# A change to a kernel

A Trainium2 kernel in raw Bass. Each change is traced through the code before it is run; then its result is given, and at the end why.

## The inputs

From the reference program:

~~~python
kernel_name = 'mk_adj_preln_d1_adj_r2_bc9330'
_drawn_inputs = setup_inputs
def setup_inputs(seed: int=0):
    np.random.seed(seed)
    _w = jnp.asarray
    def _rec_inputs():
        import jax
        import jax.numpy as jnp
        _gk = jax.random.key(seed)
        x = -0.0002928 + 1 * jax.random.normal(jax.random.fold_in(_gk, 1), (64, 128, 256), jnp.float32)
        _a = jax.random.bernoulli(jax.random.fold_in(_gk, 2), 0.125, (64, 128, 128))
        adj = _a.astype(jnp.int32)
        return (x, adj)
    x, adj = _rec_inputs()
    def _L0_gnn_setup():
        import jax, jax.numpy as jnp
        import numpy as np
        L = 3
        D = 256
        B, N = (8, 512)
        EPS = 1e-05
        def layernorm(x, gamma, beta):
            mu = jnp.mean(x, axis=-1, keepdims=True)
            var = jnp.var(x, axis=-1, keepdims=True)
            return (x - mu) * jax.lax.rsqrt(var + EPS) * gamma + beta
        key = jax.random.key(seed)
        ks = jax.random.split(key, 12)
        s = 1.0 / np.sqrt(D)
        node_features = jax.random.normal(ks[0], (B, N, D), dtype=jnp.float32)
        adjacency_matrix = jax.random.randint(ks[1], (B, N, N), 0, 2, dtype=jnp.int32)
        return {'node_features': node_features, 'adjacency_matrix': adjacency_matrix, 'attn_w': jax.random.normal(ks[2], (L, 2 * D), dtype=jnp.float32) * (1.0 / np.sqrt(2 * D)), 'attn_b': jax.random.normal(ks[3], (L,), dtype=jnp.float32) * 0.01, 'W1': jax.random.normal(ks[4], (L, D, 4 * D), dtype=jnp.float32) * s, 'b1': jnp.zeros((L, 4 * D), dtype=jnp.float32), 'W2': jax.random.normal(ks[5], (L, 4 * D, D), dtype=jnp.float32) * (1.0 / np.sqrt(4 * D)), 'b2': jnp.zeros((L, D), dtype=jnp.float32), 'g1': jnp.ones((L, D), dtype=jnp.float32), 'beta1': jnp.zeros((L, D), dtype=jnp.float32), 'g2': jnp.ones((L, D), dtype=jnp.float32), 'beta2': jnp.zeros((L, D), dtype=jnp.float32)}
    _L0_gnn_all = _L0_gnn_setup()
    _L0_gnn_in = {k: v for k, v in _L0_gnn_all.items() if k in ('attn_w', 'attn_b', 'W1', 'b1', 'W2', 'b2', 'g1', 'beta1', 'g2', 'beta2')}
    del _L0_gnn_all
    return {'x': x, 'adj': adj, 'L0_gnn_attn_w': _L0_gnn_in['attn_w'], 'L0_gnn_attn_b': _L0_gnn_in['attn_b'], 'L0_gnn_W1': _L0_gnn_in['W1'], 'L0_gnn_b1': _L0_gnn_in['b1'], 'L0_gnn_W2': _L0_gnn_in['W2'], 'L0_gnn_b2': _L0_gnn_in['b2'], 'L0_gnn_g1': _L0_gnn_in['g1'], 'L0_gnn_beta1': _L0_gnn_in['beta1'], 'L0_gnn_g2': _L0_gnn_in['g2'], 'L0_gnn_beta2': _L0_gnn_in['beta2']}
def setup_inputs(seed=0):
    import zlib
    import numpy as np
    out = dict(_drawn_inputs(seed))
    spreads = {'L0_gnn_b1': (0.0, 0.1),
     'L0_gnn_b2': (0.0, 0.1),
     'L0_gnn_g1': (1.0, 0.2),
     'L0_gnn_beta1': (0.0, 0.1),
     'L0_gnn_g2': (1.0, 0.2),
     'L0_gnn_beta2': (0.0, 0.1)}
    factors = {'L0_gnn_attn_b': 64.0}
    for name, (base, spread) in spreads.items():
        noise = np.random.default_rng([zlib.crc32(name.encode()), seed]).standard_normal(out[name].shape)
        drawn = base * np.exp(spread * noise) if base else spread * noise
        out[name] = jnp.asarray(drawn.astype(out[name].dtype))
    for name, factor in factors.items():
        out[name] = (out[name] * factor).astype(out[name].dtype)
    return out
~~~

## The kernel

This version passes the check below. Parts that the changes do not touch are left out, as marked.

~~~python
from contextlib import ExitStack
import concourse.bass as bass
from concourse import mybir
from concourse.alu_op_type import AluOpType as ALU
ACT = mybir.ActivationFunctionType
AX_X = mybir.AxisListType.X
F32 = mybir.dt.float32
# ... lines 8 to 13 stand in the diff
EPS = 1e-5
SLOPE = 0.2
BIG = 3.0e38
POOL_CHUNKS = (0, 7)
LAG = 2
def gnn_kernel(nc, x, adj, attn_w, attn_b, W1, b1, W2, b2, g1, beta1, g2, beta2, out):
    B, N, D = x.shape
    L, _, HID = W1.shape
    assert N == P and D % P == 0 and HID % P == 0 and B % GPI == 0
    ITEMS = B // GPI
    KD = D // P
    KH = HID // P
    BANKS = GPI * D // 512
    PER = GPI // BANKS
    STEPS = L * ITEMS
    assert KH == 8 and ITEMS % 2 == 0 and BANKS == 2 and KD == 2 and GPI * P == 512
    with ExitStack() as ctx:
        def sb(name, shape, dt=F32):
            return ctx.enter_context(nc.sbuf_tensor(name, shape, dt))
        def ps(name, shape):
            return ctx.enter_context(nc.psum_tensor(name, shape, F32))
# ... lines 35 to 41 stand in the diff
        W2hi = sb("W2hi", [P, KH, D], F32R)
        W2lo = sb("W2lo", [P, KH, D], F32R)
        W1raw = sb("W1raw", [P, KD, HID])
        W2raw = sb("W2raw", [P, KH, D])
        ab = sb("ab", [P, L])
        rows = sb("rows", [P, 2, 7, D])
        b1c = sb("b1c", [P, L, KH])
        g1c = sb("g1c", [P, L, KD])
        be1c = sb("be1c", [P, L, KD])
        ident = sb("ident", [P, P])
        xin = sb("xin", [P, GPI, D])
        adjin = sb("adjin", [P, GPI, P], I32)
        ssc = sb("ssc", [P, 2, GPI])
        t = sb("t", [P, P, GPI])
        e = sb("e", [P, GPI, P])
        eT = sb("eT", [P, GPI, P])
# ... lines 58 to 64 stand in the diff
        G = sb("G", [P, 2, TOK])
        Ghi = [sb(f"Ghi{b}", [P, TOK], F32R) for b in range(4)]
        Glo = [sb(f"Glo{b}", [P, TOK], F32R) for b in range(4)]
        junk = sb("junk", [P, 2, D], BF16)
        st0 = sb("st0", [P, GPI, 6])
        st1 = sb("st1", [P, GPI, 6])
        st2 = sb("st2", [P, GPI, 6])
        mv0 = sb("mv0", [P, GPI, 2])
        mv1 = sb("mv1", [P, GPI, 2])
        mv2 = sb("mv2", [P, GPI, 2])
        ve0 = sb("ve0", [P, GPI])
        ve1 = sb("ve1", [P, GPI])
        ve2 = sb("ve2", [P, GPI])
        rs0 = sb("rs0", [P, GPI])
# ... lines 79 to 82 left out
        nmr1 = sb("nmr1", [P, GPI])
# ... lines 84 to 86 left out
        U = ps("U", [P, 2, 512])
        F = ps("F", [P, 2, BANKS, 512])
        T = ps("T", [P, 2, 512])
# ... lines 90 to 93 left out
        cb_ready = sem("cb_ready")
# ... lines 95 to 101 left out
        w2_ready = sem("w2_ready")
        w1_hi = sem("w1_hi")
        w2_hi = sem("w2_hi")
        in_bn = sem("in_bn")
        in_mv = sem("in_mv")
        in_rs = sem("in_rs")
# ... lines 108 to 114 stand in the diff
        sj_stored = sem("sj_stored")
        sj_loaded = sem("sj_loaded")
        t_ready = sem("t_ready")
        max_steps = sem("max_steps")
        exp_done = sem("exp_done")
        et_ready = sem("et_ready")
# ... lines 121 to 124 left out
        bn1 = sem("bn1")
        mv1_done = sem("mv1_done")
        rs1_steps = sem("rs1_steps")
        n1_done = sem("n1_done")
        ht_psum = sem("ht_psum")
# ... lines 130 to 138 left out
        hres_steps = sem("hres_steps")
        x2_done = sem("x2_done")
# ... lines 141 to 150 left out
        G2, BE2, G1, CB, B2 = 2, 3, 4, 5, 6
        def row(l, j):
            return rows[:, l % 2, j, :]
        def row4(l, j):
            return rows[:, l % 2, j, :].unsqueeze(1).broadcast_to([P, GPI, D])
        sj_dram = nc.dram_tensor("sj_dram", [P, GPI], F32, kind="Internal").ap()
        def steps(engine, body):
            for l in range(L):
                head = 3 if l == 0 else 1
                tail = ITEMS - 5 if l == 0 else ITEMS - 3
# ... lines 161 to 165 left out
                for i in range(tail, ITEMS):
                    body(l, i, i % 2)
        def at(l, i, off):
            n = l * ITEMS + i + off
            if isinstance(n, int) and not 0 <= n < STEPS:
                return None
            return n
        def group(l, i, off):
            return (i + off) % ITEMS if isinstance(i, int) else i + off
        def layer(l, i, off):
            return (l * ITEMS + i + off) // ITEMS if isinstance(i, int) else l
        def input_group(l, i, off):
            return i + off if l == 0 and (not isinstance(i, int) or i + off < ITEMS) else None
        def last_of_layer(l, i):
            return isinstance(i, int) and i == ITEMS - 1 and l < L - 1
        def first_of_layer(l, i):
            return l > 0 and isinstance(i, int) and i == 0
        def after(engine, semaphore, value):
            if not isinstance(value, int) or value > 0:
                engine.wait_ge(semaphore, value)
# ... lines 186 to 192 left out
        def _(sp):
            def load(n):
                if not (isinstance(n, int) and n == 0):
                    sp.wait_ge(x0_done, GPI * n)
                    sp.wait_ge(mask_done, n)
# ... lines 198 to 200 left out
            def load_aw(l, done):
                sp.dma_start(rows[:, l % 2, 0:2, :].rearrange("p a d -> p (a d)"),
                             attn_w[l].partition_broadcast(P)).then_inc(done, 16)
            def load_rows(l, done):
                for j, src in ((G2, g2), (BE2, beta2), (G1, g1), (CB, beta1), (B2, b2)):
# ... lines 206 to 217 left out
            with sp.Fori(2, ITEMS) as n:
# ... lines 219 to 225 left out
            sp.wait_ge(x_done, GPI * ITEMS)
# ... lines 227 to 229 left out
            sp.wait_ge(x0_done, GPI * ITEMS)
            sp.dma_start(xin[:, :, :], x_g[0, :, :, :]).then_inc(s_xin, 16)
            with sp.Fori(0, ITEMS - 1) as g:
# ... lines 233 to 235 left out
            for q in range(0, GPI, 2):
                sp.wait_ge(x_done, GPI * (STEPS - 1) + q + 1)
                sp.dma_start(out_g[ITEMS - 1, :, q, :], xs[:, ITEMS - 1, q, :]).then_inc(s_out, 16)
            sp.wait_ge(s_out, 16 * (ITEMS - 1 + GPI))
        @block.gpsimd
        def _(pool):
            nc.gpsimd.memset(ident[:, :], 0.0).then_inc(s_id, 1)
# ... lines 243 to 246 left out
            nc.gpsimd.affine_select(out=ident[:, :], in_=ident[:, :], compare_op=ALU.not_equal, fill=1.0,
                                    base=0, pattern=[[-1, P]], channel_multiplier=1).then_inc(s_id, 1)
            def rstd(n, mv, mv_done, ve, rs, steps_sem):
                pool.wait_ge(mv_done, GPI * (n + 1))
                nc.gpsimd.tensor_tensor(ve[:, :], mv[:, :, 1], epsc[:, :], ALU.add).then_inc(steps_sem, 1)
                pool.wait_ge(steps_sem, 2 * n + 1)
                nc.gpsimd.tensor_tensor(rs[:, :], ve[:, :], mhalf[:, :], ALU.pow).then_inc(steps_sem, 1)
            def rstd1(n):
                pool.wait_ge(mv1_done, GPI * (n + 1))
                after(pool, n1_done, GPI * n)
                nc.gpsimd.tensor_tensor(ve1[:, :], mv1[:, :, 1], epsc[:, :], ALU.add).then_inc(rs1_steps, 1)
                nc.gpsimd.tensor_tensor(nm1[:, :], mv1[:, :, 0], mone[:, :], ALU.mult).then_inc(rs1_steps, 1)
# ... lines 259 to 261 left out
                nc.gpsimd.tensor_tensor(nmr1[:, :], nm1[:, :], rs1[:, :], ALU.mult).then_inc(rs1_steps, 1)
            def w1_lo(l, c0, c1):
                pool.wait_ge(w1_hi, KH * l + c1)
                cols = slice(c0 * P, c1 * P)
                nc.gpsimd.tensor_tensor(W1lo[:, :, cols], W1raw[:, :, cols], W1hi[:, :, cols].bitcast(F32),
                                        ALU.subtract).then_inc(w1_ready, c1 - c0)
            def w2_lo(l, c0, c1):
                pool.wait_ge(w2_hi, KH * l + c1)
                nc.gpsimd.tensor_tensor(W2lo[:, c0:c1, :], W2raw[:, c0:c1, :], W2hi[:, c0:c1, :].bitcast(F32),
                                        ALU.subtract).then_inc(w2_ready, c1 - c0)
            def split_h(n, p):
                after(pool, u_ready, KH * (n - 1))
                for k in range(KD):
                    pool.wait_ge(h_act, 2 * (KD * n + k) + 2)
# ... lines 276 to 281 left out
            rstd(0, mv0, in_mv, ve0, rs0, in_rs)
            w1_lo(0, 0, KH)
            rstd(1, mv0, in_mv, ve0, rs0, in_rs)
            w2_lo(0, 0, 3)
            rstd1(0)
            rstd(2, mv0, in_mv, ve0, rs0, in_rs)
            split_h(0, 0)
            w2_lo(0, 3, KH)
            rstd(3, mv0, in_mv, ve0, rs0, in_rs)
            def output(n, g):
                pool.wait_ge(x_done, GPI * (n + 1))
                pool.wait_ge(s_xin, 16 * (ITEMS + g + 1))
                nc.gpsimd.tensor_tensor(xs[:, g, :, :], xs[:, g, :, :], xin[:, :, :], ALU.add).then_inc(o_ready, 1)
            def body(l, i, p):
                nxt, prev = at(l, i, 1), at(l, i, -1)
                split_g(at(l, i, 0), 0)
                if nxt is not None:
# ... lines 299 to 308 stand in the diff
            steps(pool, body)
            for b in range(BANKS):
                two = slice(b * PER, (b + 1) * PER)
                pool.wait_ge(mv2_done, GPI * (STEPS - 1) + (b + 1) * PER)
                nc.gpsimd.tensor_tensor(ve2[:, two], mv2[:, two, 1], epsc[:, two], ALU.add).then_inc(rs2_steps, 1)
                pool.wait_ge(rs2_steps, 2 * (STEPS - 1) + 2 * b + 1)
                nc.gpsimd.tensor_tensor(rs2[:, two], ve2[:, two], mhalf[:, two], ALU.pow).then_inc(rs2_steps, 1)
        @block.scalar
        def _(act):
            def features(n):
                act.wait_ge(in_nmr, n + 1)
                for q in range(GPI):
# ... lines 321 to 332 stand in the diff
                nc.scalar.dma_start(sj_dram, sij[:, g, GPI:2 * GPI]).then_inc(sj_stored, 16)
            def load_sj(n):
                act.wait_ge(sj_stored, 16 * (n - 1))
                act.wait_ge(exp_done, GPI * n)
                nc.scalar.dma_start(t[:, :, :].rearrange("p j q -> p (j q)"),
                                    sj_dram.rearrange("j q -> (j q)").partition_broadcast(P)).then_inc(sj_loaded, 16)
            def copy_eT(n):
# ... lines 340 to 349 stand in the diff
                after(act, u_ready, KH * (n - 1))
                for k in range(KD):
                    act.wait_ge(ht_psum, KD * n + k + 1)
                    for dst in (hT, Hhi[p]):
                        nc.scalar.activation(dst[:, k, :], T[:, k, :], ACT.Identity, bias=be1c[:, l, k:k + 1],
                                             scale=g1c[:, l, k:k + 1]).then_inc(h_act, 1)
            def w1_hi_part(l, c0, c1):
                act.wait_ge(s_w1raw, 16 * (l + 1))
                if l:
                    act.wait_ge(u_ready, KH * (ITEMS * l - 1) + c1)
                cols = slice(c0 * P, c1 * P)
                nc.scalar.copy(W1hi[:, :, cols], W1raw[:, :, cols]).then_inc(w1_hi, c1 - c0)
            def w2_hi_part(l, c0, c1):
                act.wait_ge(s_w2raw, 16 * (l + 1))
                if l:
                    act.wait_ge(w2_done, KH * (ITEMS * l - 1) + c1)
                nc.scalar.copy(W2hi[:, c0:c1, :], W2raw[:, c0:c1, :]).then_inc(w2_hi, c1 - c0)
            def gelu(n, l, c):
# ... lines 368 to 370 left out
                    wait_glo(act, n, c - 2)
                elif not isinstance(n, int) or n > 0:
                    wait_glo(act, n - 1, KH + c - 2)
                nc.scalar.activation(G[:, c % 2, :], U[:, c % 2, :], ACT.Gelu, bias=b1c[:, l, c:c + 1]).then_inc(gelu_done, 1)
                after(act, w2_done, m - 3)
# ... lines 376 to 424 stand in the diff
            steps(act, body)
            for q in range(1, GPI, 2):
                act.wait_ge(x_done, GPI * (STEPS - 1) + q + 1)
                nc.scalar.dma_start(out_g[ITEMS - 1, :, q, :], xs[:, ITEMS - 1, q, :]).then_inc(s_out, 16)
        @block.vector
        def _(dve):
            dve.wait_ge(s_id, 5)
            def dots(m, g, l, qs=range(GPI)):
                if l:
                    dve.wait_ge(x_done, GPI * (m - ITEMS + 1))
                if l == 2:
                    dve.wait_ge(s_rows2, 16 * 6)
                for q in qs:
                    if l == 0:
                        dve.wait_ge(x0_done, GPI * m + q + 1)
                    for a in range(2):
                        k = 2 * q + a
                        if k >= 2:
                            dve.wait_ge(dots_done, 2 * GPI * m + k - 1)
                        nc.vector.scalar_tensor_tensor(
                            out=junk[:, k % 2, :], in0=xs[:, g, q, :], scalar=1.0, in1=row(l, a), op0=ALU.mult,
                            op1=ALU.mult, accum_out=sij[:, g, a * GPI + q:a * GPI + q + 1]).then_inc(dots_done, 1)
            def statistics0(n):
                dve.wait_ge(s_xin, 16 * (n + 1))
                for q in range(GPI):
                    nc.vector.bn_stats(st0[:, q, :], xin[:, q, :]).then_inc(in_bn, 1)
            def aggregate0(n):
                for q in range(GPI):
                    nc.vector.bn_aggr(mv0[:, q, :], st0[:, q, :]).then_inc(in_mv, 1)
            def minus_mean(n):
                dve.wait_ge(in_rs, 2 * n + 2)
                nc.vector.scalar_tensor_tensor(out=nmr[:, :], in0=mv0[:, :, 0], scalar=-1.0, in1=rs0[:, :],
                                               op0=ALU.mult, op1=ALU.mult).then_inc(in_nmr, 1)
            def mask(n):
                dve.wait_ge(s_adj, 16 * (n + 1))
                nc.vector.scalar_tensor_tensor(
# ... lines 461 to 509 stand in the diff
            def split_g(n, c):
                m = KH * n + c
                dve.wait_ge(gelu_done, 2 * m + 2)
                nc.vector.tensor_tensor(Glo[c % 4][:, :], G[:, c % 2, :], Ghi[c % 4][:, :].bitcast(F32),
                                        ALU.subtract).then_inc(glo_ready, 1)
# ... lines 515 to 531 stand in the diff
                    nc.vector.bn_stats(st2[:, q, :], f_of(p, q)).then_inc(bn2, 1)
            def aggregate2(n):
                for q in range(GPI):
                    nc.vector.bn_aggr(mv2[:, q, :], st2[:, q, :]).then_inc(mv2_done, 1)
            def centre2(n, g, p, l):
                for q in range(GPI):
                    dve.wait_ge(mv2_done, GPI * n + q + 1)
                    nc.vector.scalar_tensor_tensor(out=xs[:, g, q, :], in0=f_of(p, q), scalar=mv2[:, q, 0:1],
                                                   in1=row(l, G2), op0=ALU.subtract, op1=ALU.mult).then_inc(f_free, 1)
            def finish2(n, g, l):
                dve.wait_ge(rs2_steps, 2 * n + 2)
                for q in range(GPI):
                    dve.wait_ge(f_free, GPI * n + q + 1)
                    nc.vector.scalar_tensor_tensor(out=xs[:, g, q, :], in0=xs[:, g, q, :], scalar=rs2[:, q:q + 1],
                                                   in1=row(l, BE2), op0=ALU.mult, op1=ALU.add).then_inc(x_done, 1)
            def w1_lo(l, c0, c1):
                dve.wait_ge(w1_hi, KH * l + c1)
                cols = slice(c0 * P, c1 * P)
                nc.vector.tensor_tensor(W1lo[:, :, cols], W1raw[:, :, cols], W1hi[:, :, cols].bitcast(F32),
                                        ALU.subtract).then_inc(w1_ready, c1 - c0)
            def w2_lo(l, c0, c1):
                dve.wait_ge(w2_hi, KH * l + c1)
                nc.vector.tensor_tensor(W2lo[:, c0:c1, :], W2raw[:, c0:c1, :], W2hi[:, c0:c1, :].bitcast(F32),
                                        ALU.subtract).then_inc(w2_ready, c1 - c0)
            def input_moments(n):
# ... lines 557 to 666 stand in the diff
            last = STEPS - 1
            dve.wait_ge(s_xin, 16 * 2 * ITEMS)
            nc.vector.tensor_tensor(xin[:, :, :], xin[:, :, :],
                                    row4(L - 1, BE2), ALU.add).then_inc(xb_ready, 1)
            lp = last % 2
            dve.wait_ge(hres_steps, 2 * STEPS)
# ... lines 673 to 679 stand in the diff
                    nc.vector.bn_stats(st2[:, q, :], f_of(lp, q)).then_inc(bn2, 1)
                dve.wait_ge(bn2, GPI * last + (b + 1) * PER)
                for q in range(b * PER, (b + 1) * PER):
                    nc.vector.bn_aggr(mv2[:, q, :], st2[:, q, :]).then_inc(mv2_done, 1)
            dve.wait_ge(xb_ready, 1)
            for b in range(BANKS):
                for q in range(b * PER, (b + 1) * PER):
                    dve.wait_ge(mv2_done, GPI * last + q + 1)
                    nc.vector.scalar_tensor_tensor(out=xs[:, ITEMS - 1, q, :], in0=f_of(lp, q), scalar=mv2[:, q, 0:1],
                                                   in1=row(L - 1, G2), op0=ALU.subtract, op1=ALU.mult).then_inc(f_free, 1)
                dve.wait_ge(rs2_steps, 2 * last + 2 * b + 2)
                for q in range(b * PER, (b + 1) * PER):
                    dve.wait_ge(f_free, GPI * last + q + 1)
                    nc.vector.scalar_tensor_tensor(out=xs[:, ITEMS - 1, q, :], in0=xs[:, ITEMS - 1, q, :],
                                                   scalar=rs2[:, q:q + 1], in1=xin[:, q, :], op0=ALU.mult,
                                                   op1=ALU.add).then_inc(x_done, 1)
        @block.tensor
        def _(pe):
            def sj_rows(n):
                pe.wait_ge(dots_done, 2 * GPI * (n + 1))
                for q in range(GPI):
                    last = nc.tensor.transpose(T[:, 0, q * P:(q + 1) * P],
                                               sij[:, n, GPI + q:GPI + q + 1].to_broadcast([P, P]), ident[:, :])
                last.then_inc(sjb_ready, 1)
            def transpose_e(n):
                pe.wait_ge(exp_done, GPI * (n + 1))
                after(pe, h_act, 2 * KD * n)
                for q in range(GPI):
                    last = nc.tensor.transpose(T[:, 1, q * P:(q + 1) * P], e[:, q, :], ident[:, :])
                last.then_inc(et_ready, 1)
            def aggregate(n, g):
                pe.wait_ge(et_copied, n + 1)
                for q in range(GPI):
                    last = nc.tensor.matmul(T[:, q // PER, (q % PER) * D:(q % PER + 1) * D], eT[:, q, :],
# ... lines 714 to 724 stand in the diff
                if first:
                    pe.wait_ge(w1_ready, KH * l + c + 1)
                if c == 0:
                    pe.wait_ge(h_act, 2 * KD * (n + 1))
                after(pe, gelu_done, 2 * (m - 1))
                cols = slice(c * P, (c + 1) * P)
                pairs = [(w, h, k) for w, h in ((W1hi, Hhi[p]), (W1lo, Hhi[p]), (W1hi, Hlo[p])) for k in range(KD)]
                for at_, (w, h, k) in enumerate(pairs):
                    if c == 0 and h is Hlo[p]:
                        pe.wait_ge(h_lo, KD * n + k + 1)
                    last = nc.tensor.matmul(U[:, c % 2, :], w[:, k, cols], h[:, k, :],
                                            start=(at_ == 0), stop=(at_ == len(pairs) - 1))
                last.then_inc(u_ready, 1)
            def w2(n, p, l, c, first):
# ... lines 739 to 741 left out
                if c == 0:
                    after(pe, f_free, GPI * (n - 1))
                pe.wait_ge(gelu_done, 2 * m + 2)
                wait_glo(pe, n, c)
                for b in range(BANKS):
                    last = w2_bank(p, c, b)
                last.then_inc(w2_done, 1)
            def w2_bank(p, c, b):
                for q in range(b * PER, (b + 1) * PER):
                    toks = slice(q * P, (q + 1) * P)
                    pairs = ((Ghi[c % 4], W2hi), (Ghi[c % 4], W2lo), (Glo[c % 4], W2hi))
                    for at_, (g, w) in enumerate(pairs):
                        d0 = (q % PER) * D
                        last = nc.tensor.matmul(F[:, p, b, d0:d0 + D], g[:, toks], w[:, c, :],
                                                start=(c == 0 and q % PER == 0 and at_ == 0),
                                                stop=(c == KH - 1 and q % PER == PER - 1 and at_ == len(pairs) - 1))
                return last
            pe.wait_ge(s_id, 5)
# ... lines 760 to 783 stand in the diff
                for c in range(KH - LAG, KH):
                    if b == 0:
                        pe.wait_ge(gelu_done, 2 * (KH * last_n + c) + 2)
                        wait_glo(pe, last_n, c)
                    last = w2_bank(last_n % 2, c, b)
                last.then_inc(half_done, 1)
# ... lines 790 to 809 left out
~~~

## The check

Each version is built for the chip and then run in the instruction-level simulator with its race detector on. The run must end, and the outputs must be finite and agree with the reference within bounds. A version can fail by a data race, a semaphore race, a deadlock, NaN or inf, wrong values, a read of memory that it has not written, or a refusal by the build. The simulator fills memory that was never written with NaN and refuses most reads of bytes that still belong to an earlier tile. The race detector takes semaphore waits and drains, with what follows from them, as order. Queue order serves between TensorE's matmuls and transposes, except in the row-tile case below; on another engine it does not order a compute instruction's write after an earlier compute instruction's read, whatever the distance. It also counts as data races, when nothing orders them, two engines on one PSUM bank and 32-partition quadrant, reads included; two matmuls from different row tiles of one tiling mode into one bank and quadrant; and two Pool instructions in which different Q7 cores both read or both write the same 16 partitions, the cores being counted from each operand's start partition. A wait on an engine's compute instruction covers its earlier compute instructions. Most reads of SBUF or PSUM bytes last written under another tensor's name are refused, padding included.

## Change 1, to the kernel above

~~~diff
--- before.py
+++ after.py
@@ -8,6 +8,7 @@
 F32R = mybir.dt.float32r
 BF16 = mybir.dt.bfloat16
 I32 = mybir.dt.int32
+U8 = mybir.dt.uint8
 P = 128
 GPI = 4
 TOK = GPI * P
@@ -35,7 +36,7 @@
         def sem(name):
             return ctx.enter_context(nc.semaphore(name))
         xs = sb("xs", [P, ITEMS, GPI, D])
-        masked = sb("masked", [P, ITEMS, GPI, P], BF16)
+        masked = sb("masked", [P, ITEMS, GPI, P], U8)
         sij = sb("sij", [P, ITEMS, 2 * GPI])
         W1hi = sb("W1hi", [P, KD, HID], F32R)
         W1lo = sb("W1lo", [P, KD, HID], F32R)
@@ -58,7 +59,8 @@
         negm = sb("negm", [P, GPI])
         den = sb("den", [P, GPI])
         rden = sb("rden", [P, GPI])
-        r = [sb(f"r{b}", [P, GPI, D]) for b in range(2)]
+        r = sb("r", [P, GPI, D])
+        hres = [sb(f"hres{b}", [P, GPI, D]) for b in range(2)]
         hT = sb("hT", [P, KD, TOK])
         Hhi = [sb(f"Hhi{b}", [P, KD, TOK], F32R) for b in range(2)]
         Hlo = [sb(f"Hlo{b}", [P, KD, TOK], F32R) for b in range(2)]
@@ -108,7 +110,6 @@
         in_nmr = sem("in_nmr")
         x0_done = sem("x0_done")
         mask_done = sem("mask_done")
-        mask_ready = sem("mask_ready")
         dots_done = sem("dots_done")
         s_copied = sem("s_copied")
         sjb_ready = sem("sjb_ready")
@@ -299,10 +300,10 @@
                     rstd1(nxt)
                 if prev is not None:
                     rstd(prev, mv2, mv2_done, ve2, rs2, rs2_steps)
+                if input_group(l, i, 4) is not None:
+                    rstd(input_group(l, i, 4), mv0, in_mv, ve0, rs0, in_rs)
                 if nxt is not None:
                     split_h(nxt, 1 - p)
-                if input_group(l, i, 4) is not None:
-                    rstd(input_group(l, i, 4), mv0, in_mv, ve0, rs0, in_rs)
                 if prev is not None and layer(l, i, -1) == L - 1:
                     output(prev, group(l, i, -1))
                 split_g(at(l, i, 0), KH - 1)
@@ -321,12 +322,21 @@
                     nc.scalar.activation(xs[:, n, q, :], xin[:, q, :], ACT.Relu, bias=nmr[:, q:q + 1],
                                          scale=rs0[:, q:q + 1]).then_inc(x0_done, 1)
             def exps(n):
-                act.wait_ge(max_steps, 2 * (n + 1))
+                act.wait_ge(max_steps, 3 * (n + 1))
                 after(act, et_ready, n)
                 after(act, rden_ready, n)
                 for q in range(GPI):
                     nc.scalar.activation(e[:, q, :], t[:, :, q], ACT.Exp, bias=negm[:, q:q + 1],
                                          accum_out=den[:, q:q + 1]).then_inc(exp_done, 1)
+            def add_si(n, p):
+                act.wait_ge(s_copied, n + 1)
+                if isinstance(n, int) and n < 2:
+                    act.wait_ge(sjb_ready, n + 1)
+                else:
+                    act.wait_ge(sj_loaded, 16 * (n - 1))
+                for q in range(GPI):
+                    rows_q = T[:, 0, q * P:(q + 1) * P] if isinstance(n, int) and n < 2 else t[:, :, q]
+                    nc.scalar.activation(t[:, :, q], rows_q, ACT.Identity, bias=ssc[:, p, q:q + 1]).then_inc(t_ready, 1)
             def store_sj(n, g):
                 act.wait_ge(dots_done, 2 * GPI * (n + 1))
                 after(act, sj_loaded, 16 * (n - 2))
@@ -340,10 +350,10 @@
                 act.wait_ge(et_ready, n + 1)
                 after(act, agg_ready, BANKS * n)
                 nc.scalar.copy(eT[:, :, :], T[:, 1, :].rearrange("p (q j) -> p q j", q=GPI)).then_inc(et_copied, 1)
-            def normalise1(n, p):
+            def normalise1(n):
                 act.wait_ge(rs1_steps, 4 * n + 4)
                 for q in range(GPI):
-                    nc.scalar.activation(r[p][:, q, :], r[p][:, q, :], ACT.Identity, bias=nmr1[:, q:q + 1],
+                    nc.scalar.activation(r[:, q, :], r[:, q, :], ACT.Identity, bias=nmr1[:, q:q + 1],
                                          scale=rs1[:, q:q + 1]).then_inc(n1_done, 1)
             def affine_h(n, l, p):
                 after(act, h_lo, KD * n)
@@ -376,49 +386,56 @@
                 nc.scalar.activation(Ghi[c % 4][:, :], U[:, c % 2, :], ACT.Gelu, bias=b1c[:, l, c:c + 1]).then_inc(gelu_done, 1)
             features(0)
             w1_hi_part(0, 0, KH)
+            add_si(0, 0)
             exps(0)
             copy_eT(0)
             features(1)
             w2_hi_part(0, 0, KH)
-            normalise1(0, 0)
+            normalise1(0)
             act.wait_ge(s_const2, 16 * CONSTS2)
             affine_h(0, 0, 0)
+            add_si(1, 1)
             features(2)
             exps(1)
             store_sj(2, 2)
+            copy_eT(1)
             load_sj(2)
+            features(3)
+            add_si(2, 0)
             def body(l, i, p):
                 n, nxt, far, last = at(l, i, 0), at(l, i, 1), at(l, i, 2), at(l, i, 3)
                 for c in range(KH):
                     gelu(n, l, c)
-                    if c == 0 and nxt is not None:
-                        copy_eT(nxt)
+                    if c == 0 and far is not None:
+                        exps(far)
                     if c == 1:
-                        if input_group(l, i, 3) is not None:
-                            features(input_group(l, i, 3))
                         if last_of_layer(l, i):
                             w1_hi_part(l + 1, 0, 2)
                         if first_of_layer(l, i):
                             w2_hi_part(l, 4, 5)
-                    if c == 2 and far is not None:
-                        exps(far)
-                    if c == 3:
+                    if c == 2 and nxt is not None:
+                        normalise1(nxt)
+                    if c == 3 and last is not None:
+                        store_sj(last, group(l, i, 3))
+                    if c == 4:
                         if nxt is not None:
-                            normalise1(nxt, 1 - p)
-                    if c == 4:
+                            affine_h(nxt, layer(l, i, 1), 1 - p)
                         if last is not None:
-                            store_sj(last, group(l, i, 3))
+                            load_sj(last)
+                    if c == 5:
+                        if input_group(l, i, 4) is not None:
+                            features(input_group(l, i, 4))
                         if last_of_layer(l, i):
                             w1_hi_part(l + 1, 2, 5)
                         if first_of_layer(l, i):
                             w2_hi_part(l, 5, KH)
-                    if c == 5:
-                        if nxt is not None:
-                            affine_h(nxt, layer(l, i, 1), 1 - p)
+                    if c == 6:
+                        if far is not None:
+                            copy_eT(far)
                         if last is not None:
-                            load_sj(last)
-                    if c == 6 and last_of_layer(l, i):
-                        w1_hi_part(l + 1, 5, 7)
+                            add_si(last, 1 - p)
+                        if last_of_layer(l, i):
+                            w1_hi_part(l + 1, 5, 7)
                     if c == KH - 1 and last_of_layer(l, i):
                         w1_hi_part(l + 1, 7, KH)
                         w2_hi_part(l + 1, 0, 4)
@@ -461,49 +478,39 @@
                     out=masked[:, n, :, :], in0=adjin[:, :, :], scalar=-1.0,
                     in1=ident[:, :].unsqueeze(1).broadcast_to([P, GPI, P]), op0=ALU.mult,
                     op1=ALU.is_ge).then_inc(mask_done, 1)
-            def scale_mask(n):
-                dve.wait_ge(mask_done, n + 1)
-                nc.vector.tensor_scalar(masked[:, n, :, :], masked[:, n, :, :], -BIG, None, ALU.mult).then_inc(mask_ready, 1)
             def copy_s(n, g, p, l):
                 dve.wait_ge(dots_done, 2 * GPI * (n + 1))
                 after(dve, t_ready, GPI * (n - 1))
                 nc.vector.tensor_scalar(ssc[:, p, :], sij[:, g, 0:GPI], ab[:, l:l + 1], None, ALU.add).then_inc(s_copied, 1)
-            def score_sums(n, g, p):
-                dve.wait_ge(s_copied, n + 1)
-                if isinstance(n, int) and n < 2:
-                    dve.wait_ge(sjb_ready, n + 1)
-                    after(dve, exp_done, GPI * n)
-                else:
-                    dve.wait_ge(sj_loaded, 16 * (n - 1))
-                for q in range(GPI):
-                    rows = T[:, 0, q * P:(q + 1) * P] if isinstance(n, int) and n < 2 else t[:, :, q]
-                    nc.vector.scalar_tensor_tensor(
-                        out=t[:, :, q], in0=rows, scalar=ssc[:, p, q:q + 1],
-                        in1=masked[:, g, q, :], op0=ALU.add, op1=ALU.add).then_inc(t_ready, 1)
-            def leaky(n):
+            def mask_leaky_max(n, g, l):
+                if l == 0:
+                    dve.wait_ge(mask_done, n + 1)
                 dve.wait_ge(t_ready, GPI * (n + 1))
+                nc.vector.scalar_tensor_tensor(out=t[:, :, :], in0=masked[:, g, :, :].rearrange("p q j -> p j q"),
+                                               scalar=-BIG, in1=t[:, :, :], op0=ALU.mult,
+                                               op1=ALU.add).then_inc(max_steps, 1)
+                dve.wait_ge(max_steps, 3 * n + 1)
                 nc.vector.scalar_tensor_tensor(out=t[:, :, :], in0=t[:, :, :], scalar=SLOPE, in1=t[:, :, :],
                                                op0=ALU.mult, op1=ALU.max).then_inc(max_steps, 1)
-            def minus_max(n):
-                dve.wait_ge(max_steps, 2 * n + 1)
+                dve.wait_ge(max_steps, 3 * n + 2)
                 nc.vector.tensor_reduce(negm[:, :], t[:, :, :].rearrange("p j q -> p q j"), AX_X, ALU.max,
                                         negate=True).then_inc(max_steps, 1)
             def reciprocal(n):
                 dve.wait_ge(exp_done, GPI * (n + 1))
                 nc.vector.reciprocal(rden[:, :], den[:, :]).then_inc(rden_ready, 1)
-            def residual(n, g, p):
+            def residual(n, g):
                 dve.wait_ge(rden_ready, n + 1)
                 after(dve, ht_psum, KD * n)
-                after(dve, x2_done, n - 1)
+                after(dve, hres_steps, 2 * n)
                 for q in range(GPI):
                     dve.wait_ge(agg_ready, BANKS * n + q // PER + 1)
                     nc.vector.scalar_tensor_tensor(
-                        out=r[p][:, q, :], in0=T[:, q // PER, (q % PER) * D:(q % PER + 1) * D],
+                        out=r[:, q, :], in0=T[:, q // PER, (q % PER) * D:(q % PER + 1) * D],
                         scalar=rden[:, q:q + 1], in1=xs[:, g, q, :], op0=ALU.mult, op1=ALU.add).then_inc(r_done, 1)
-            def statistics1(n, p):
+            def statistics1(n):
                 for q in range(GPI):
                     dve.wait_ge(r_done, GPI * n + q + 1)
-                    nc.vector.bn_stats(st1[:, q, :], r[p][:, q, :]).then_inc(bn1, 1)
+                    nc.vector.bn_stats(st1[:, q, :], r[:, q, :]).then_inc(bn1, 1)
             def aggregate1(n):
                 for q in range(GPI):
                     nc.vector.bn_aggr(mv1[:, q, :], st1[:, q, :]).then_inc(mv1_done, 1)
@@ -515,17 +522,18 @@
             def add_rows(l):
                 nc.vector.tensor_tensor(row(l, CB), row(l, CB), row(l, B2), ALU.add).then_inc(cb_ready, 1)
             def h_rows(n, p, l):
-                dve.wait_ge(ht_psum, KD * (n + 1))
-                nc.vector.tensor_tensor(r[p][:, :, :], r[p][:, :, :], row4(l, G1), ALU.mult).then_inc(hres_steps, 1)
+                dve.wait_ge(n1_done, GPI * (n + 1))
+                after(dve, x2_done, n - 1)
+                nc.vector.tensor_tensor(hres[p][:, :, :], r[:, :, :], row4(l, G1), ALU.mult).then_inc(hres_steps, 1)
                 dve.wait_ge(hres_steps, 2 * n + 1)
-                nc.vector.tensor_tensor(r[p][:, :, :], r[p][:, :, :], row4(l, CB), ALU.add).then_inc(hres_steps, 1)
+                nc.vector.tensor_tensor(hres[p][:, :, :], hres[p][:, :, :], row4(l, CB), ALU.add).then_inc(hres_steps, 1)
             def f_of(p, q):
                 return F[:, p, q // PER, (q % PER) * D:(q % PER + 1) * D]
             def residual2(n, p):
                 dve.wait_ge(hres_steps, 2 * (n + 1))
                 dve.wait_ge(w2_done, KH * (n + 1))
                 nc.vector.tensor_tensor(F[:, p, :, :], F[:, p, :, :],
-                                        r[p][:, :, :].rearrange("p (b q) d -> p b (q d)", q=PER), ALU.add).then_inc(x2_done, 1)
+                                        hres[p][:, :, :].rearrange("p (b q) d -> p b (q d)", q=PER), ALU.add).then_inc(x2_done, 1)
             def statistics2(n, p):
                 dve.wait_ge(x2_done, n + 1)
                 for q in range(GPI):
@@ -557,110 +565,102 @@
                 statistics0(n)
                 dve.wait_ge(in_bn, GPI * (n + 1))
                 aggregate0(n)
-            def scores(n, g, p, l):
-                copy_s(n, g, p, l)
-                score_sums(n, g, p)
-                leaky(n)
-                minus_max(n)
             input_moments(0)
             mask(0)
             minus_mean(0)
-            scale_mask(0)
             dve.wait_ge(s_const, 16 * CONSTS)
             dots(0, 0, 0)
-            scores(0, 0, 0, 0)
+            copy_s(0, 0, 0, 0)
             input_moments(1)
             mask(1)
+            mask_leaky_max(0, 0, 0)
             minus_mean(1)
-            scale_mask(1)
+            dots(1, 1, 0)
+            copy_s(1, 1, 1, 0)
             reciprocal(0)
-            residual(0, 0, 0)
-            statistics1(0, 0)
+            residual(0, 0)
+            statistics1(0)
             dve.wait_ge(bn1, GPI)
             aggregate1(0)
-            dots(1, 1, 0)
             input_moments(2)
             mask(2)
             minus_mean(2)
-            scale_mask(2)
-            scores(1, 1, 1, 0)
+            mask_leaky_max(1, 1, 0)
             dots(2, 2, 0)
+            copy_s(2, 2, 0, 0)
             input_moments(3)
             mask(3)
-            scale_mask(3)
             dve.wait_ge(s_rows, 16 * ROWS)
             add_rows(0)
             add_rows(1)
+            minus_mean(3)
             dve.wait_ge(cb_ready, 2)
             h_rows(0, 0, 0)
+            mask_leaky_max(2, 2, 0)
             def body(l, i, p):
                 n, nxt, far, last, prev = at(l, i, 0), at(l, i, 1), at(l, i, 2), at(l, i, 3), at(l, i, -1)
-                feat, new = input_group(l, i, 3), input_group(l, i, 4)
+                new = input_group(l, i, 4)
                 for c in range(KH):
-                    if c == 5 and prev is not None:
+                    if c == 2 and prev is not None:
                         dve.wait_ge(bn2, GPI * (prev + 1))
-                    if c == 5 and new is not None:
+                    if c == 3 and new is not None:
                         dve.wait_ge(in_bn, GPI * (new + 1))
                     if c not in POOL_CHUNKS:
                         split_g(n, c)
                     if c == 0:
-                        if feat is not None:
-                            minus_mean(feat)
                         if nxt is not None:
                             reciprocal(nxt)
+                            residual(nxt, group(l, i, 1))
+                            statistics1(nxt)
+                            dve.wait_ge(bn1, GPI * (nxt + 1))
                         if first_of_layer(l, i):
                             w1_lo(l, 7, KH)
-                            w2_lo(l, 0, 4)
-                        if far is not None:
-                            scores(far, group(l, i, 2), p, layer(l, i, 2))
-                    if c == 1:
-                        if prev is not None:
-                            residual2(prev, 1 - p)
-                        if nxt is not None:
-                            residual(nxt, group(l, i, 1), 1 - p)
-                    if c == 2:
-                        if nxt is not None:
-                            statistics1(nxt, 1 - p)
-                            dve.wait_ge(bn1, GPI * (nxt + 1))
                         if last is not None:
                             dots(last, group(l, i, 3), layer(l, i, 3), range(1))
                         if nxt is not None:
                             aggregate1(nxt)
-                        if last_of_layer(l, i):
-                            w1_lo(l + 1, 0, 2)
-                    if c == 3:
-                        if first_of_layer(l, i):
-                            w2_lo(l, 4, 5)
                         if last is not None:
                             dots(last, group(l, i, 3), layer(l, i, 3), range(1, GPI))
-                    if c == 4:
+                        if first_of_layer(l, i):
+                            w2_lo(l, 0, 4)
                         if prev is not None:
+                            residual2(prev, 1 - p)
                             statistics2(prev, 1 - p)
-                        if new is not None:
-                            statistics0(new)
-                    if c == 5:
+                    if c == 2:
                         if prev is not None:
                             aggregate2(prev)
                             centre2(prev, group(l, i, -1), 1 - p, layer(l, i, -1))
                         if new is not None:
+                            statistics0(new)
+                        if last_of_layer(l, i):
+                            w1_lo(l + 1, 0, 2)
+                        if first_of_layer(l, i):
+                            w2_lo(l, 4, 5)
+                    if c == 3:
+                        if new is not None:
                             aggregate0(new)
                             mask(new)
+                        if prev is not None:
+                            finish2(prev, group(l, i, -1), layer(l, i, -1))
+                    if c == 4:
+                        if new is not None:
+                            minus_mean(new)
+                        if l == 1 and isinstance(i, int) and i == ITEMS - 1:
+                            dve.wait_ge(cb_ready, L)
+                        if nxt is not None:
+                            h_rows(nxt, 1 - p, layer(l, i, 1))
+                        if last is not None:
+                            copy_s(last, group(l, i, 3), 1 - p, layer(l, i, 3))
+                    if c == 5:
                         if last_of_layer(l, i):
                             w1_lo(l + 1, 2, 5)
                         if first_of_layer(l, i):
                             w2_lo(l, 5, KH)
-                    if c == 6:
-                        if prev is not None:
-                            finish2(prev, group(l, i, -1), layer(l, i, -1))
-                        if new is not None:
-                            scale_mask(new)
                     if c == KH - 1:
                         if l == 1 and isinstance(i, int) and i == ITEMS - 2:
                             add_rows(2)
-                        if l == 1 and isinstance(i, int) and i == ITEMS - 1:
-                            dve.wait_ge(cb_ready, L)
-                        if nxt is not None:
-                            h_rows(nxt, 1 - p, layer(l, i, 1))
+                        if last is not None:
+                            mask_leaky_max(last, group(l, i, 3), layer(l, i, 3))
                         if last_of_layer(l, i):
                             w1_lo(l + 1, 5, 7)
             steps(dve, body)
@@ -673,7 +673,7 @@
             for b in range(BANKS):
                 dve.wait_ge(half_done, b + 1)
                 nc.vector.tensor_tensor(F[:, lp, b, :], F[:, lp, b, :],
-                                        r[lp][:, b * PER:(b + 1) * PER, :].rearrange("p q d -> p (q d)"),
+                                        hres[lp][:, b * PER:(b + 1) * PER, :].rearrange("p q d -> p (q d)"),
                                         ALU.add).then_inc(x2_done, 1)
                 dve.wait_ge(x2_done, last + b + 1)
                 for q in range(b * PER, (b + 1) * PER):
@@ -714,11 +714,11 @@
                                             xs[:, g, q, :], start=True, stop=True, skip_group_check=True)
                     if q % PER == PER - 1:
                         last.then_inc(agg_ready, 1)
-            def transpose_h(n, p):
+            def transpose_h(n):
                 pe.wait_ge(n1_done, GPI * (n + 1))
                 for k in range(KD):
                     for q in range(GPI):
-                        last = nc.tensor.transpose(T[:, k, q * P:(q + 1) * P], r[p][:, q, k * P:(k + 1) * P], ident[:, :])
+                        last = nc.tensor.transpose(T[:, k, q * P:(q + 1) * P], r[:, q, k * P:(k + 1) * P], ident[:, :])
                     last.then_inc(ht_psum, 1)
             def w1(n, p, l, c, first):
                 m = KH * n + c
@@ -760,24 +760,26 @@
             sj_rows(0)
             transpose_e(0)
             aggregate(0, 0)
-            transpose_h(0, 0)
+            transpose_h(0)
             pe.wait_ge(h_act, 2)
             sj_rows(1)
+            transpose_e(1)
+            aggregate(1, 1)
             def body(l, i, p):
                 n, nxt, far, prev = at(l, i, 0), at(l, i, 1), at(l, i, 2), at(l, i, -1)
                 first = isinstance(i, int) and i == 0
                 for c in range(KH):
                     w1(n, p, l, c, first)
-                    if c == 0 and nxt is not None:
-                        transpose_e(nxt)
+                    if c == 6 and far is not None:
+                        transpose_e(far)
+                    if c == KH - 1 and far is not None:
+                        aggregate(far, group(l, i, 2))
                     if c >= LAG:
                         w2(n, p, l, c - LAG, first)
                     elif prev is not None:
                         w2(prev, 1 - p, layer(l, i, -1), KH - LAG + c, False)
-                    if c == 1 and nxt is not None:
-                        aggregate(nxt, group(l, i, 1))
-                    if c == 5 and nxt is not None:
-                        transpose_h(nxt, 1 - p)
+                    if c == 4 and nxt is not None:
+                        transpose_h(nxt)
             steps(pe, body)
             last_n = STEPS - 1
             for b in range(BANKS):
~~~

### Trace

1. Hunks in order.
 - `U8` is added and `masked` becomes uint8.
 - `r` becomes one buffer, and the pair `hres` is new. `mask_ready` goes.
 - Pool: `rstd` of input group +4 moves before `split_h`.
 - ACT: `add_si` is new (reads T bank 0 or `t`, increments `t_ready`). `exps` waits on `3 * (n + 1)`. The order of prologue and body changes: `exps(far)` c=0, `normalise1` c=2, `affine_h` c=4, `features(+4)` c=5, `copy_eT(far)` and `add_si(last)` c=6.
 - DVE: `scale_mask`, `score_sums`, `leaky` and `minus_max` go; `mask_leaky_max` arrives (`max_steps` +3). `h_rows` goes from `r` to `hres`. The body is reordered.
 - The tail reads `hres[lp]`.
 - PE: `transpose_e` and `aggregate` serve `far` (c=6, 7), `transpose_h(nxt)` is at c=4, and group 1's pair joins the prologue.

2. Space and values. With ITEMS=16, `masked` falls from 16 KiB to 8 KiB per partition, while `r` plus `hres` takes 12 KiB against 8 KiB, so the total shrinks. `mask` gives (-adj >= ident): a missing edge off the diagonal is 1, an edge or the diagonal is 0; both are exact in uint8. Then `masked * -BIG + t` gives t or about -3e38, and leaky makes that -6e37. The diagonal keeps each row's max an unmasked score. The view `"p q j -> p j q"` is [128,128,4], the shape of `t`, with dim 0 still the partition. Both inputs are in SBUF at partition 0, and VectorE converts dtypes on load. Legal.

3. Prologue, first group. ACT `add_si(0)` waits `s_copied` 1 and `sjb_ready` 1, and fills all four q of `t`. DVE `mask_leaky_max(0)` waits `t_ready` 4 and leaves `max_steps` at 3; `exps(0)` wants 3. DVE reaches it after `input_moments(1)`, whose load needs `x0_done` 4 and `mask_done` 1, both already issued. No cycle.

4. Does `add_si(1)` overwrite `t` while `exps(0)` still reads it? ACT queue order does not settle that. `copy_eT(0)` waits `et_ready` 1, and PE's `transpose_e(0)` waited `exp_done` 4, so the reads are done. T bank 0: `sj_rows(1)` follows `pe.wait_ge(h_act, 2)`, so both k=0 reads of `affine_h(0)` are over. `aggregate(1)` rewrites bank 0 after `et_copied` 2, which follows `exps(1)`, itself after `add_si(1)` through `t_ready` 8. Ordered.

5. Rest of the prologue. Could `features(3)` on ACT stall before `add_si(2)` while DVE waits for `t_ready` 12? DVE issues `minus_mean(3)` before `mask_leaky_max(2, 2, 0)`. That needs Pool `rstd(3)`, after `split_h(0)` and `w2_lo(0,3,8)`; these need `affine_h(0)` and `w2_hi` 8, earlier on ACT. `load_sj(2)` waits `sj_stored` 16 and `exp_done` 8; `add_si(2)` waits `sj_loaded` 16*(3-2... ) and this index needs redoing in the next step.

6. Correction: `16 * (n - 1)` with n=2 is 16, one load, which matches. For n=3 it is 32. `store_sj(3)` waits `sj_loaded` 16*(3-2)=16, so `sj_dram` has been read before it is rewritten.

7. Body at step n, cycle question. DVE c=0: `reciprocal(nxt)` needs exps from the step before; `residual(nxt)` needs `aggregate(nxt)`, PE c=7 of the step before; `dots(last)` needs `features(n+3)`, ACT c=5 of step n-1 (group 3 is in the prologue). `residual2(prev)` needs `w2(prev,7)`, issued by PE at c=1 after `w1(n,1)`, whose own wait in a middle step is only for earlier gelus. Its glo chunk 7 is Pool's, issued at the end of the step before.
 ACT c=2 `normalise1(nxt)` needs Pool `rstd1`, fed by `aggregate1` before `residual2`. PE c=4 `transpose_h(nxt)` sits after `w2(n,2)`, which needs DVE's c=2 split; gelu 2 needs only Pool's chunk 0. ACT c=4 follows. DVE c=3 `finish2(prev)` needs Pool `rstd(prev)`, fed at c=2; Pool `rstd(new)` is fed by `aggregate0` before `finish2`. DVE c=4 `minus_mean(new)` and `h_rows(nxt)` need Pool and ACT c=2. ACT c=5 takes `in_nmr`. PE c=6 `transpose_e(far)` precedes `w2(n,4)` and needs ACT c=0 and c=4. ACT c=6 `add_si(last)` needs `copy_s(last)` from DVE c=4. DVE c=7 then runs. Every arrow points back.

8. Single `r`. `residual(nxt)` writes it after `ht_psum` 2*nxt (PE reads done) and `hres_steps` 2*nxt (both `h_rows(n)` operations done); `h_rows(n)` waited `n1_done`. The earlier `bn_stats` reads were covered by the `bn1` wait. `transpose_h` and `h_rows` only read. This closes.

9. `hres[p]`. `h_rows(nxt)` waits `x2_done` nxt-1 = n, so `residual2(n-1)`, last reader of that parity, has finished. `residual2(n)` waits `hres_steps` 2(n+1). The tail waits `hres_steps, 2 * STEPS` = 96; `h_rows(47)` runs in step 46, so 96 is reached.

10. T banks in a middle step. `transpose_e(far)` on bank 1 waits `h_act` 4*far, so all of `affine_h(nxt)` is over, and with it `residual(nxt)`. `aggregate(far)` follows `et_copied`. `residual` reads a bank only after that bank's `agg_ready`. `transpose_h` waits `n1_done`, later than `residual`. The Trainium skill warns that any two engines on one bank and quadrant collide; here no pair remains unordered.

11. Shared small buffers. `negm` and `t` for `last`: `load_sj(last)` waits `exp_done` 4*last, covering `exps(far)`, and the reduce follows through `t_ready`. `ssc`: `copy_s(last)` waits `t_ready` 4*(last-1). `den`: `exps(far)` waits `rden_ready` far. `rs0` and `nmr` for `new`: DVE has waited `x0_done` for group n+3 in `dots`, so `features(n+3)` is finished before `aggregate0(new)` releases Pool. `mv1` and `st1`: `h_rows(n)` waited `n1_done`. `st2` and `mv2`: `centre2` and `finish2` carry the waits.

12. Layer edges. Layer 0 runs singly up to i=2 and from i=11; symbolic i stays at most 10, so `i+4` is at most 14, and later layers reach 12+3=15. `w1_lo(l+1,0,2)` at DVE c=2 follows ACT c=1; `(2,5)` is c=5 on both; `(5,7)` is ACT c=6 then DVE c=7; `(7,8)` is the next step's c=0, before PE's `w1(n,7)`. `w2_lo(l,0,4)` precedes `residual2`; PE needs it from c=2. `w2_lo(4,5)` and `(5,8)` trail ACT c=1 and c=5. `add_rows(2)` at step 30 precedes the `cb_ready` wait and `h_rows(32)` at step 31. SP's waits on weight loads are left out.

13. Forecast. Nothing found fails. The riskiest access is the single `r` rewritten by `residual(nxt)`, closed by `after(dve, hres_steps, 2 * n)` with `after(dve, ht_psum, KD * n)`. What risk remains lies in the omitted SP lines. The version is expected to pass.

Verdict before the run: it passes the check (chance of passing: 87 in 100).

### Result

The version passed the check. It also gave the right result on a Trainium2 chip.

## Why change 1 passed

A near version deadlocked:

~~~text
DeadlockException: Deadlock detected!
simulate(): machine quiescent with 17 timeline(s) still parked — deadlock:
  Core 0: DVE waits for an instruction of its own.
  The program has branches, so an instruction said to be still to come may never run.
  Core 0: DVE is stuck at I-4114 (RegisterAlu, just before kernel.py:488): mask_done (Sem120) is 8 and must be >= 16. DVE I-4058 (TensorScalarPtr, kernel.py:477) adds 1 on each pass of its loop, and DVE is stuck in that loop at I-4114; 2 more instructions would add to it.
[cut]
~~~

From that version to this one:

~~~diff
--- before.py
+++ after.py
@@ -483,6 +483,7 @@
                 after(dve, t_ready, GPI * (n - 1))
                 nc.vector.tensor_scalar(ssc[:, p, :], sij[:, g, 0:GPI], ab[:, l:l + 1], None, ALU.add).then_inc(s_copied, 1)
-            def mask_leaky_max(n, g):
-                dve.wait_ge(mask_done, n + 1 if isinstance(n, int) and n < ITEMS else ITEMS)
+            def mask_leaky_max(n, g, l):
+                if l == 0:
+                    dve.wait_ge(mask_done, n + 1)
                 dve.wait_ge(t_ready, GPI * (n + 1))
                 nc.vector.scalar_tensor_tensor(out=t[:, :, :], in0=masked[:, g, :, :].rearrange("p q j -> p j q"),
@@ -573,5 +574,5 @@
             input_moments(1)
             mask(1)
-            mask_leaky_max(0, 0)
+            mask_leaky_max(0, 0, 0)
             minus_mean(1)
             dots(1, 1, 0)
@@ -585,5 +586,5 @@
             mask(2)
             minus_mean(2)
-            mask_leaky_max(1, 1)
+            mask_leaky_max(1, 1, 0)
             dots(2, 2, 0)
             copy_s(2, 2, 0, 0)
@@ -596,5 +597,5 @@
             dve.wait_ge(cb_ready, 2)
             h_rows(0, 0, 0)
-            mask_leaky_max(2, 2)
+            mask_leaky_max(2, 2, 0)
             def body(l, i, p):
                 n, nxt, far, last, prev = at(l, i, 0), at(l, i, 1), at(l, i, 2), at(l, i, 3), at(l, i, -1)
@@ -660,5 +661,5 @@
                             add_rows(2)
                         if last is not None:
-                            mask_leaky_max(last, group(l, i, 3))
+                            mask_leaky_max(last, group(l, i, 3), layer(l, i, 3))
                         if last_of_layer(l, i):
                             w1_lo(l + 1, 5, 7)
~~~

The risky place is the wait on `mask_done` in `mask_leaky_max`, called for `last` at the end of DVE's body. DVE itself makes those increments, one `mask(new)` per call of `body`, inside a loop whose `n` is symbolic.

The near version read `n + 1 if isinstance(n, int) and n < ITEMS else ITEMS`. A symbolic `n` takes the `else`, so the wait was for 16. With ITEMS = 64 / 4 = 16, the count at the first symbolic trip is 4 masks from the prologue, 3 from i = 0, 1, 2 and 1 from i = 3, which makes 8. The message shows this: `mask_done (Sem120) is 8 and must be >= 16`, with DVE stuck in the loop that holds I-4058.

The passing version writes `if l == 0:` and then `dve.wait_ge(mask_done, n + 1)`. At step i the wait is for i + 4, while `mask(new)` at `c == 3` has brought the count to i + 5. The call passes `layer(l, i, 3)`, so groups of later layers skip the wait; DVE's wait for 16 at i = 12 (last = 15) already covers every mask. The deciding rule, that an engine cannot wait in a loop for increments its own later trips make, comes from the code and the message.

The trace in hindsight. The forecast was right, but the trace passed over the place that broke in the near version: no step evaluates the `mask_done` wait in the symbolic loop. Step 7 checks the cycle yet omits that wait, and step 12 checks the symbolic range without it.

Step 7 has one false phrase: "gelu 2 needs only Pool's chunk 0". The printed `gelu` also has `after(act, w2_done, m - 3)`, which is 8n - 1 if the left-out `m` is KH * n + c. PE issues that chunk at c=0 of the same step, so no cycle follows.

The loop bounds of step 12 rest on left-out lines of `steps`; the message's count of 8 supports the loop starting at i = 3. The run settles the doubt over SP's unprinted waits for these inputs.

To carry over. When a block is moved into a rolled loop, evaluate each wait with a symbolic index and compare it with the increments the same engine has made by that trip; an `isinstance(n, int)` test sends the symbolic case to its `else`.
